# A change to a kernel

A Trainium2 kernel in raw Bass. Each change is traced through the code before it is run; then its result is given, and at the end why.

## The inputs

From the reference program:

~~~python
kernel_name = 'mk_recurrent_d2_jaxref_r8_4bae57'
~~~

The reference program's inputs, by name, type and shape:

~~~text
L0_attn_x: float32 [16, 512, 128]
L0_attn_Wq: float32 [128, 1024]
L0_attn_Wkv: float32 [128, 64]
L0_attn_null_kv: float32 [64]
L0_attn_Wout: float32 [1024, 128]
L0_ffn_w_gate: int32 [384, 128]
L0_ffn_w_up: int32 [384, 128]
L0_ffn_w_down: int32 [128, 384]
L1_attn_W_qkv: float32 [128, 384]
L1_attn_b_qkv: float32 [384]
L1_attn_W_proj: float32 [128, 128]
L1_attn_b_proj: float32 [128]
L1_ffn_Win: float32 [128, 64]
L1_ffn_bin_: float32 [64]
L1_ffn_W1: float32 [64, 16]
L1_ffn_b1: float32 [64, 16]
L1_ffn_W2: float32 [64, 16]
L1_ffn_b2: float32 [64]
L1_ffn_Wout: float32 [64, 128]
L1_ffn_bout: float32 [128]
~~~

## The kernel

This version passes the check below. Parts that the changes do not touch are left out, as marked.

~~~python
import itertools
from contextlib import ExitStack
import numpy as np
import concourse.bass as bass
from concourse import mybir
F32 = mybir.dt.float32
F32R = mybir.dt.float32r
BF16 = mybir.dt.bfloat16
I32 = mybir.dt.int32
ALU = mybir.AluOpType
ACT = mybir.ActivationFunctionType
P = 128
B, T, D = 16, 512, 128
NB = T // P
H = 16
NG = 4
GH = H // NG
D0 = 64
D1 = D // H
HID = 384
NHID = HID // P
M1, IN1 = 64, 16
NE = M1 * IN1 // P
EPS = 1e-5
RING = 8
NEG = -1e30
DEQ = 1.0 / 127.0
RES = {}
# ... lines 29 to 32 left out
    RES[_name] = (_at, _at + _n)
    _at += _n
NRES = _at
STG = {"wq": (0, 1024), "qk": (1024, 2048), "sel": (2048, 3072), "exp": (3072, 4096)}
NSTG = 4096
ST2 = {"nullsel": (0, 1024), "null": (1024, 1088)}
NST2 = 1088
KOFF = (0, 512, 896, 1152)
SPANS = [(slice(P * kb, P * kb + P), slice(P * kb, T), slice(*o)) for kb, o in enumerate(((0, 512), (0, 384), (0, 256), (256, 512)))]
def kw(kb):
    return T - P * kb
def steps(text):
    return [tuple(int(x) if x.isdigit() else x for x in word.split(".")) for word in text.split()]
FIRST = steps("""
# ... lines 47 to 59 left out
BOTH = steps("""
# ... lines 61 to 78 left out
LAST = steps("""
# ... lines 80 to 86 left out
SUMS = 7
LEADS = {"kv": 0, "prep0": 0, "s1": 1, "prep1": 1}
LATE = {stp for stp in LAST}
def flow_order():
    order = [(stp, 0) for stp in FIRST]
    for i in range(1, B):
        order += [(stp, i - (stp in LATE)) for stp in BOTH]
    return order + [(stp, B - 1) for stp in LAST]
# ... lines 95 to 97 left out
        self.banks, self.bank_filled, self.bank_drained = banks, bank_filled, bank_drained
        self.unit, uses, turn = {}, [0] * 8, 0
        self.lead, made = {}, [0, 0]
        for stp, i in order:
# ... lines 102 to 122 left out
    def _plan(self, i, name):
        return self.unit[name[0] if isinstance(name[0], tuple) else name, i]
    def bank(self, i, *name):
        return self.banks[self._plan(i, name)[0]]
    def filled(self, i, *name):
        return self.bank_filled[self._plan(i, name)[0]]
    def drained(self, i, *name):
        return self.bank_drained[self._plan(i, name)[0]]
    def at(self, i):
        return (lambda *name: self.bank(i, *name), lambda *name: self.filled(i, *name), lambda *name: self.drained(i, *name))
    def nth(self, i, *name):
        return self._plan(i, name)[1] + 1
    def after(self, i, *name):
        return self._plan(i, name)[1] + 2
    def distinct(self, i, own, *names):
        last = {}
        for name in names:
            b, k = self.unit[name, i]
            if b != self.unit[own, i][0] and k >= self.unit[last.get(b, name), i][1]:
                last[b] = name
        return last.values()
def two_layers(nc, x_d, res_d, stg_d, st2_d, wout_d, wg_d, wu_d, wd_d, out_d):
    with ExitStack() as ctx:
        def sb(name, shape, dt=F32):
            return ctx.enter_context(nc.sbuf_tensor(name, shape, dt))
        def sem(name):
            return ctx.enter_context(nc.semaphore(name))
        res = sb("res", [P, NRES])
        wq_lead, wq_rest = sb("wq_lead", [P, H // 2, P], F32R), sb("wq_rest", [P, H // 2, P], F32R)
        wgu_lead, wgu_rest = sb("wgu_lead", [P, 2, NHID, P], F32R), sb("wgu_rest", [P, 2, NHID, P], F32R)
        qk_lead, qk_rest = sb("qk_lead", [P, 2, NG, P], F32R), sb("qk_rest", [P, 2, NG, P], F32R)
        sel = sb("sel", [P, H // 2, P], F32R)
        spread = sb("spread", [P, NE, P], F32R)
        wout = sb("wout", [P, H // 2, P])
        wdown = sb("wdown", [P, NHID, P])
        null_out = sb("null_out", [P, P])
        ident_b, maskk_b = sb("ident_b", [P, P], BF16), sb("maskk_b", [P, P], BF16)
        half_neg = sb("half_neg", [P, NB])
# ... lines 161 to 166 left out
        k_lead, k_rest = sb("k_lead", [P, T], F32R), sb("k_rest", [P, 2, T], F32R)
# ... lines 168 to 171 left out
        o0, o1 = sb("o0", [P, H // 2, T]), sb("o1", [P, NG, T])
        probs = sb("probs0", [P, GH, 1280]), sb("probs1", [P, GH, 1280])
        key_sum = sb("key_sum", [P, 2 * GH, 384])
        v1 = sb("v1", [P, NB, H * (D1 + 1) + 32 - (D1 + 1)])
# ... lines 176 to 181 left out
        rt_in = sb("rt_in", [P, NB, P])
        rt_r, rt_f = cut1, sb("rt_f", [P, T])[:]
        gated0, f1 = sb("gated0", [P, T]), sb("f1", [P, T])
# ... lines 185 to 187 left out
        g1 = xf
        rec1 = sb("rec1", [P, 2, H])
        banks = [ctx.enter_context(nc.psum_tensor(f"bank{n}", [P, T], F32)) for n in range(8)]
        stage = probs[0][:].rearrange("p h c -> p (h c)")
        stage2 = o0[:].rearrange("p h c -> p (h c)")
        stage_i = o1[:].rearrange("p h c -> p (h c)").bitcast(I32)
        def R(name):
            return res[:, RES[name][0]:RES[name][1]]
        ident = R("ident")
        counts = {}
        def counting(name, per, step=1, base=0):
            s = sem(name)
            counts[s.name] = per, step, base
            return s
        def count(i, s, n):
            per, step, base = counts[s.name]
            return (i * per + n + base) * step
# ... lines 205 to 209 left out
        rstd_made = counting("rstd0_made", 1), counting("rstd1_made", 1)
# ... lines 211 to 222 left out
        th_made = counting("th0_made", NHID + 1), counting("th1_made", 1)
        dve_chain = sem("dve_chain0"), sem("dve_chain1")
        passed = sem("passed")
        loads, setup_v, setup_p, setup_g, setup_b = sem("loads"), sem("setup_v"), sem("setup_p"), sem("setup_g"), sem("setup_b")
        flow = Flow(flow_order(), banks, bank_filled, bank_drained)
        nth, after = flow.nth, flow.after
        block = ctx.enter_context(nc.Block())
        @block.sync
        def _(sp):
            sp.dma_start(res[:], res_d).then_inc(loads, 16)
            sp.dma_start(stage[:, 0:NSTG], stg_d).then_inc(loads, 16)
            sp.dma_start(stage2[:, 0:NST2], st2_d).then_inc(loads, 16)
            sp.dma_start(wout[:], wout_d.rearrange("(c p) n -> p c n", p=P)).then_inc(loads, 16)
            sp.dma_start(stage_i[:, 0:HID], wg_d).then_inc(loads, 16)
            sp.dma_start(stage_i[:, HID:2 * HID], wu_d).then_inc(loads, 16)
            sp.dma_start(stage_i[:, 2 * HID:3 * HID].rearrange("p (c n) -> p c n", c=NHID),
                         wd_d.rearrange("(c p) n -> p c n", p=P)).then_inc(loads, 16)
            xv = x_d.rearrange("b (n p) d -> b p n d", p=P)
            ov = out_d.rearrange("b (n p) d -> b p n d", p=P)
            sp.dma_start(x_t[:], xv[0]).then_inc(x_loaded, 16)
            for stp, i in flow.order:
                bank, filled, drained = flow.at(i)
                kind = stp[0]
                if kind == "xt" and stp[1] == 0:
                    sp.wait_ge(xn_made[0], count(i, xn_made[0], 1))
                    sp.sem_inc(passed, 1)
                    if i + 1 < B:
                        sp.dma_start(x_t[:], xv[i + 1]).then_inc(x_loaded, 16)
                elif kind == "lt":
                    sp.wait_ge(out_stored, count(i, out_stored, 0))
                    sp.sem_inc(passed, 1)
                    sp.dma_start(x1_t[:], xv[i]).then_inc(x_reloaded, 16)
                elif kind == "prep0":
                    p = stp[1]
                    r, made = 2 * p % RING, q_top[p % 4]
                    rest = q_rest[:, p % 2, :].bitcast(F32)
                    up, low = slice(0, D0), slice(D0, P)
                    sp.wait_ge(lead_made[0], flow.lead[stp, i])
                    sp.sem_inc(passed, 1)
                    sp.dma_start(q_two[up, r, :].bitcast(F32), q_max[up, r, :].bitcast(F32)).then_inc(made, 16)
                    sp.dma_start(q_two[low, r + 1, :].bitcast(F32), q_max[low, r, :].bitcast(F32)).then_inc(made, 16)
                    sp.wait_ge(drained(stp), after(i, stp))
                    sp.sem_inc(passed, 1)
                    sp.dma_start(q_two[low, r, :].bitcast(F32), rest[up]).then_inc(made, 16)
                    sp.dma_start(q_two[up, r + 1, :].bitcast(F32), rest[low]).then_inc(made, 16)
                    sp.dma_start(q_max[low, r + 1, :].bitcast(F32), q_max[low, r, :].bitcast(F32)).then_inc(made, 16)
                elif kind == "mt":
                    layer, g = stp[1:]
                    src = max_t[layer][:, g % 2, :].bitcast(F32)
                    sp.wait_ge(drained(stp), after(i, stp))
                    sp.sem_inc(passed, 1)
                    if layer == 0:
                        for j in range(GH):
                            r, top = (GH * g + j) % RING, (0 if j % 2 else D0)
                            sp.dma_start(q_max[top:top + 2, r, :].bitcast(F32), src[8 * j:8 * j + 8]).then_inc(q_rows, 16)
                    else:
                        for j in range(GH):
                            sp.dma_start(q1_st[32 * j + 24:32 * j + 26, g % 2, :].bitcast(F32),
                                         src[8 * j:8 * j + 8]).then_inc(q1_rows, 16)
                elif kind == "proj":
                    sp.wait_ge(out_made, count(i, out_made, 1))
                    sp.sem_inc(passed, 1)
                    sp.dma_start(ov[i], x1_t[:]).then_inc(out_stored, 16)
            sp.wait_ge(out_stored, 16 * (B + 1))
            sp.wait_ge(x_loaded, 16 * B)
        @block.gpsimd
        def _(pool):
            ones = v1[:, :, 0:H * (D1 + 1)].rearrange("p n (h c) -> p n h c", h=H)[:, :, :, D1]
            for b in range(8):
                pool.sem_inc(bank_drained[b], 1)
            pool.sem_inc(out_stored, 16)
            nc.gpsimd.memset(half_neg[:], -0.5).then_inc(setup_g, 1)
            nc.gpsimd.memset(q_max[:].bitcast(F32), 0.0).then_inc(setup_g, 1)
            nc.gpsimd.memset(k_rest[:].bitcast(F32), 0.0).then_inc(setup_g, 1)
            nc.gpsimd.memset(rt_in[:], 0.0).then_inc(setup_g, 1)
            nc.gpsimd.memset(v1[:], 0.0).then_inc(setup_g, 1)
            pool.wait_ge(setup_g, 5)
            nc.gpsimd.memset(k_rest[D0:D0 + 2, 0, :].bitcast(F32), -1.0).then_inc(setup_g, 1)
            pool.wait_ge(setup_g, 6)
            nc.gpsimd.memset(k_rest[0:2, 1, :].bitcast(F32), -1.0).then_inc(setup_g, 1)
            pool.wait_ge(setup_g, 7)
            nc.gpsimd.memset(ones, 1.0).then_inc(setup_g, 1)
            pool.wait_ge(setup_g, 8)
            def rstd_of(i, layer):
                pool.wait_ge(var_made[layer], count(i, var_made[layer], 1))
                nc.gpsimd.tensor_tensor(rstd[:], var_e[:], half_neg[:], ALU.pow).then_inc(rstd_made[layer], 1)
            def diagonals(pr, u):
                first = pr[:, :, 0:1024].rearrange("p h (n c) -> p h n c", n=2)[:, :, :, 0:P]
                second = pr[:, :, 768:1280].rearrange("p h (n c) -> p h n c", n=2)[:, :, :, P:2 * P]
                return first if u == 1 else second
            def causal(pr):
                for j in range(2):
                    last = nc.gpsimd.affine_select(pr[:, j], pr[:, j], [[0, 2], [1, P]], ALU.is_ge, 0.0, base=0, channel_multiplier=-1)
                return last
            def add_keys(i, h):
                pr, total = probs[0][:, (h - 1) % GH:h % GH + 1, :], key_sum[:, (h - 1) % (2 * GH):h % (2 * GH) + 1, :]
                if h % GH == 1 and (i >= 1 or h >= 2 * GH):
                    pool.wait_ge(probs_used, count(i, probs_used, h // GH - 1))
                pool.wait_ge(selected, count(i, selected, h + 1))
                for n, (kb, wide) in enumerate(((1, 384), (2, 256), (3, 128))):
                    at = KOFF[kb]
                    if n >= 1:
                        pool.wait_ge(keys_added, count(i, keys_added, 3 * (h // 2) + n))
                    nc.gpsimd.tensor_tensor(total[:, :, 384 - wide:384], (pr[:, :, P:T] if n == 0 else total[:, :, 384 - wide:384]),
                                            pr[:, :, at:at + wide], ALU.add).then_inc(keys_added, 1)
            for stp, i in flow.order:
                bank, filled, drained = flow.at(i)
                kind = stp[0]
                if kind == "ln":
                    rstd_of(i, stp[1])
                elif kind == "st" and stp[1] == 0 and stp[2] % 2 == 1 and stp[3] >= 1:
                    h, u = stp[2:]
                    pool.wait_ge(drained(stp), after(i, stp))
                    causal(diagonals(probs[0][:, (h - 1) % GH:h % GH + 1, :], u)).then_inc(selected, 1)
                    if u == 2:
                        add_keys(i, h)
        @block.scalar
        def _(act):
            def copy(out, in_):
                return nc.scalar.activation(out, in_, ACT.Copy)
            act.wait_ge(loads, 16 * 7)
            act.wait_ge(setup_v, 1)
            act.wait_ge(setup_g, 8)
            for stp, i in flow.order:
                bank, filled, drained = flow.at(i)
                kind = stp[0]
# ... lines 349 to 355 left out
                    ps = bank(stp)
                    copy(k_lead[:], ps[:]).then_inc(lead_made[0], 1)
                elif kind == "prep0":
                    act.wait_ge(filled(stp), nth(i, stp))
                    ps = bank(stp)
                    copy(q_max[:, 2 * stp[1] % RING, :], ps[:]).then_inc(lead_made[0], 1)
                elif kind == "prep1":
# ... lines 363 to 373 left out
                elif kind == "mt":
# ... lines 375 to 378 left out
                    if layer == 0:
# ... lines 380 to 382 left out
                        nc.scalar.activation(p_null[:, GH * g:GH * g + GH, :], p_arg[:, GH * g:GH * g + GH, :],
                                                              ACT.Exp, scale=D0 ** -0.5).then_inc(p_null_made, 1)
                elif kind == "st" and stp[1] == 0:
                    h, u = stp[2:]
                    if u == 0 and (i >= 1 or h >= GH):
                        act.wait_ge(probs_used, count(i, probs_used, h // GH))
                    a, b = ((0, 512), (512, 896), (896, 1280))[u]
                    act.wait_ge(filled(stp), nth(i, stp))
                    ps = bank(stp)
                    nc.scalar.activation(probs[0][:, h % GH, a:b], ps[:, 0:b - a], ACT.Exp,
                                         scale=float(D0) ** -0.5).then_inc(drained(stp), 1)
                elif kind == "st":
                    g, u = stp[2:]
# ... lines 396 to 424 left out
                    ps = bank("den")
                    copy(den_s[:], ps[:]).then_inc(drained("den"), 1)
                elif kind == "rt":
                    act.wait_ge(filled(stp), nth(i, stp))
                    ps = bank(stp)
                    copy(rt_r[:], ps[:])
                    copy(rt_f, ps[:]).then_inc(drained(stp), 1)
# ... lines 432 to 459 left out
        @block.vector
        def _(dve):
            v = nc.vector
            dve.wait_ge(loads, 16 * 7)
            n = 0
            def setup(ins):
                nonlocal n
                n += 1
                ins.then_inc(setup_b, 1)
                dve.wait_ge(setup_b, n)
            def stg(name):
                return stage[:, STG[name][0]:STG[name][1]]
            def cut_weights(lead, rest, full):
                setup(v.tensor_copy(lead, full))
                setup(v.tensor_tensor(rest, full, lead.bitcast(F32), ALU.subtract))
            cut_weights(wq_lead[:].rearrange("p h n -> p (h n)"), wq_rest[:].rearrange("p h n -> p (h n)"), stg("wq"))
            cut_weights(qk_lead[:].rearrange("p a g n -> p (a g n)"), qk_rest[:].rearrange("p a g n -> p (a g n)"), stg("qk"))
            setup(v.tensor_copy(sel[:].rearrange("p h n -> p (h n)"), stg("sel")))
            setup(v.tensor_copy(spread[:].rearrange("p h n -> p (h n)"), stg("exp")))
            setup(v.tensor_copy(ident_b[:], ident))
            setup(v.tensor_copy(maskk_b[:], R("maskk")))
            null_row = stage2[:, ST2["null"][0]:ST2["null"][1]]
            for h in range(H):
                setup(v.tensor_tensor(gated0[:, 0:D0], stg("wq")[:, D0 * h:D0 * h + D0], null_row, ALU.mult))
                setup(v.tensor_reduce(R("vs")[:, D0 + h:D0 + h + 1], gated0[:, 0:D0], mybir.AxisListType.X, ALU.add))
            deq = stage[:, 0:3 * HID]
            setup(v.tensor_copy(deq, stage_i[:, 0:3 * HID]))
            setup(v.tensor_scalar(deq, deq, DEQ, None, ALU.mult))
            cut_weights(wgu_lead[:].rearrange("p a c n -> p (a c n)"), wgu_rest[:].rearrange("p a c n -> p (a c n)"),
                        deq[:, 0:2 * HID])
            setup(v.tensor_scalar(wdown[:].rearrange("p c n -> p (c n)"), deq[:, 2 * HID:3 * HID], 0.5, None, ALU.mult))
            dve.wait_ge(setup_p, 1)
            setup(v.tensor_copy(null_out[:], banks[0][:, 0:P]))
            v.tensor_copy(gated0[:, 0:1], ident[:, 0:1]).then_inc(setup_v, 1)
            chained = itertools.count(1), itertools.count(1)
            for stp, i in flow.order:
                bank, filled, drained = flow.at(i)
# ... lines 497 to 517 left out
                        last = v.tensor_scalar(xn[:, n, :], (x_t, x1_t)[layer][:, n, :], mv[:, n, 0:1], rstd[:, n:n + 1],
                                               ALU.subtract, ALU.mult)
                    last.then_inc(xn_made[layer], 1)
                elif kind == "xt":
                    dve.wait_ge(lead_made[stp[1]], flow.lead[stp, i])
                    ps = bank(stp)
                    v.tensor_tensor(x_rest[stp[1]][:], ps[:], x_lead[stp[1]][:].bitcast(F32),
                                    ALU.subtract).then_inc(drained(stp), 1)
                elif kind == "kv":
                    dve.wait_ge(lead_made[0], flow.lead[stp, i])
                    ps = bank(stp)
                    v.tensor_tensor(k_rest[0:D0, 0, :], ps[0:D0, :], k_lead[0:D0, :].bitcast(F32), ALU.subtract)
                    v.tensor_tensor(k_rest[D0:P, 1, :], ps[D0:P, :], k_lead[D0:P, :].bitcast(F32),
                                    ALU.subtract).then_inc(drained(stp), 1)
                elif kind == "vs":
                    dve.wait_ge(filled(stp), nth(i, stp))
                    ps = bank(stp)[:].rearrange("p (n c) -> p n c", n=NB)
                    v.tensor_copy(v0[:], ps[:, :, 0:D0])
                    v.tensor_copy(s_null[:].rearrange("p h n -> p n h"), ps[:, :, D0:D0 + H]).then_inc(drained(stp), 1)
                elif kind == "prep0":
                    p = stp[1]
# ... lines 539 to 543 left out
                elif kind == "prep1":
# ... lines 545 to 547 left out
                    for n, (which, dst) in enumerate((("q", q1_st[:, g % 2, :]), ("k", k1_st[:, g % 2, :]))):
                        dve.wait_ge(lead_made[1], flow.lead[stp, i] - 1 + n)
                        v.scalar_tensor_tensor(dst, bank("prep1", which, g)[:], R("bqk")[:, NG * n + g:NG * n + g + 1],
                                               cut1[:].bitcast(F32), ALU.add, ALU.subtract).then_inc(drained("prep1", which, g), 1)
                elif kind == "sm":
                    layer, n, u = stp[1:]
                    for name, h in [(stp, n)] if layer == 0 else [(stp + (j,), GH * n + j) for j in range(GH)]:
                        dve.wait_ge(filled(name), nth(i, name))
                        ps = bank(name)
                        dve.sem_inc(passed, 1)
# ... lines 558 to 575 left out
                    v.tensor_copy(lead.bitcast(F32R), rm).then_inc(dve_chain[layer], 1)
                    dve.wait_ge(dve_chain[layer], next(chained[layer]))
                    v.tensor_tensor(rest, rm, lead, ALU.subtract).then_inc(parts_made[layer], 1)
                elif kind == "gate":
                    dve.wait_ge(th_made[0], count(i, th_made[0], stp[1] + 1))
                    if stp[1] >= 1:
                        dve.wait_ge(drained("up", stp[1] - 1), after(i, "up", stp[1] - 1))
                    ps = bank(stp)
                    v.scalar_tensor_tensor(hg[:], th[:], 1.0, ps[:], ALU.add, ALU.mult).then_inc(drained(stp), 1)
                elif kind == "up":
                    dve.wait_ge(filled(stp), nth(i, stp))
                    ps = bank(stp)
                    dve.wait_ge(drained("gate", stp[1]), after(i, "gate", stp[1]))
                    v.tensor_tensor(hidden[:, stp[1], :], ps[:], hg[:], ALU.mult).then_inc(drained(stp), 1)
                elif kind == "down":
                    dve.wait_ge(th_made[0], count(i, th_made[0], NHID + 1))
                    ps = bank(stp)
                    v.scalar_tensor_tensor(gated0[:], th[:], 1.0, ps[:], ALU.add, ALU.mult).then_inc(drained(stp), 1)
                elif kind == "lt":
                    dve.wait_ge(filled(stp), nth(i, stp))
                    ps = bank(stp)
                    d = ps[:].rearrange("p (n j c) -> p n j c", n=NB, j=GH)
                    for g in range(NG):
# ... lines 599 to 663 left out
                elif kind == "proj":
# ... lines 665 to 671 left out
                    v.tensor_tensor(x1_t[:].rearrange("p n d -> p (n d)"), x1_t[:].rearrange("p n d -> p (n d)"),
                                    f1[:], ALU.add).then_inc(out_made, 1)
        @block.tensor
        def _(pe):
            mm = nc.tensor.matmul
            pe.wait_ge(loads, 16 * 7)
            for p in range(H // 2):
                last = mm(banks[0][:, 0:P], stage2[:, P * p:P * p + P], wout[:, p, :], start=p == 0, stop=p == H // 2 - 1)
            last.then_inc(setup_p, 1)
            pe.wait_ge(setup_v, 1)
            pe.wait_ge(setup_g, 8)
            def three(ps, w_lead, w_rest, x_l, x_r):
                mm(ps, w_lead, x_l, start=True, stop=False)
                mm(ps, w_rest, x_l, start=False, stop=False)
                return mm(ps, w_lead, x_r, start=False, stop=True)
            def masked(ps, u):
                if u < 2:
                    mm(ps[:, 0:P], maskk_b[:], ident_b[:], start=True, stop=False, skip_group_check=True)
                else:
                    both_diag = ps[:].rearrange("p (n c) -> p n c", n=2)[:, :, 0:P]
                    mm(both_diag, maskk_b[:], ident_b[:].unsqueeze(1).broadcast_to([P, 2, P]), start=True, stop=False,
                       skip_group_check=True)
            def queries(q, qs):
                return q[:, qs] if qs.stop - qs.start > P else q[:, qs].unsqueeze(1).broadcast_to([q.shape[0], 2, P])
            for stp, i in flow.order:
# ... lines 697 to 705 left out
                elif kind == "kv":
# ... lines 707 to 709 left out
                    ps = bank(stp)
                    mm(ps[:], R("wkv"), xf[:], start=True, stop=True).then_inc(filled(stp), 1)
                elif kind == "vs":
                    pe.wait_ge(drained(stp), nth(i, stp))
                    ps = bank(stp)
                    for n in range(NB):
                        last = mm(ps[:, P * n:P * n + P], xf[:, P * n:P * n + P], R("vs"), start=True, stop=True)
                    last.then_inc(filled(stp), 1)
                elif kind == "prep0":
                    h = stp[1]
                    pe.wait_ge(drained(stp), nth(i, stp))
                    three(bank(stp)[:], wq_lead[:, h], wq_rest[:, h], x_lead[0][:], x_rest[0][:]).then_inc(filled(stp), 1)
                elif kind == "prep1":
                    g = stp[1]
# ... lines 724 to 760 left out
                elif kind == "mt":
# ... lines 762 to 764 left out
                    ps = bank(stp)
                    nc.tensor.transpose(ps[0:2 * GH * NB, 0:P], max_parts[layer][:, g % 2, :], ident).then_inc(filled(stp), 1)
                elif kind == "st" and stp[1] == 0:
                    h, u = stp[2:]
                    if h % GH == 0 and u == 0:
                        pe.wait_ge(q_rows, count(i, q_rows, GH * (h // GH + 1)))
                    pe.wait_ge(drained(stp), nth(i, stp))
                    ps = bank(stp)
# ... lines 773 to 792 left out
                                last.then_inc(filled(stp + (j,)), 1)
                elif kind == "gate" or kind == "up":
                    n = 0 if kind == "gate" else 1
                    pe.wait_ge(drained(stp), nth(i, stp))
                    three(bank(stp)[:], wgu_lead[:, n, stp[1]], wgu_rest[:, n, stp[1]], x_lead[0][:],
                          x_rest[0][:]).then_inc(filled(stp), 1)
                elif kind == "down":
# ... lines 800 to 823 left out
                        last.then_inc(filled("av0", p), 1)
                elif kind == "den":
                    g = stp[1]
                    if g == 0:
                        pe.wait_ge(drained("den"), nth(i, "den"))
                    ps = bank("den")
                    pe.wait_ge(keys_added, count(i, keys_added, 3 * GH // 2 * (g + 1)))
# ... lines 831 to 836 left out
                        pe.wait_ge(probs_used, count(i, probs_used, NG))
                        pe.sem_inc(filled("den"), 1)
                elif kind == "lt":
                    pe.wait_ge(drained("den"), after(i, "den"))
                    pe.wait_ge(drained(stp), nth(i, stp))
                    ps = bank(stp)
                    for n in range(NB):
# ... lines 844 to 946 left out
def kernel(L0_attn_x, L0_attn_Wq, L0_attn_Wkv, L0_attn_null_kv, L0_attn_Wout, L0_ffn_w_gate, L0_ffn_w_up, L0_ffn_w_down,
# ... lines 948 to 953 left out
    rows = lambda v: np.broadcast_to(a(v).reshape(1, -1), (P, a(v).size))
    part = np.arange(P)
    ident = np.eye(P, dtype=f)
    maskq = np.zeros((P, T), f)
    maskq[:, T - P:] = np.where(part[None, :] > part[:, None], f(NEG), f(0))
    maskk = np.where(part[None, :] > part[:, None], f(NEG), f(0)).astype(f)
    onehot = np.zeros((P, NG, 32), f)
# ... lines 961 to 965 left out
    sel = np.zeros((P, H // 2, P), f)
    for h in range(H):
        sel[[h, H + h], h // 2, D0 * (h % 2):D0 * (h % 2) + D0] = 1
    spread = np.zeros((P, NE, P), f)
# ... lines 970 to 973 left out
    vs = np.zeros((P, P), f)
    vs[:, 0:D0] = wkv
    nullsel = np.zeros((P, H // 2, P), f)
# ... lines 977 to 980 left out
    qk = np.zeros((D, 2, NG, GH, 32), f)
# ... lines 982 to 1008 left out
    arrays = {
        "x": a(L0_attn_x),
        "res": np.ascontiguousarray(np.concatenate([packed[n] for n in RES], axis=1)),
        "stg": np.ascontiguousarray(np.concatenate([a(L0_attn_Wq), qk.reshape(D, -1), sel.reshape(P, -1), spread.reshape(P, -1)], axis=1)),
        "st2": np.ascontiguousarray(np.concatenate([nullsel.reshape(P, -1), rows(L0_attn_null_kv)], axis=1)),
        "wout": a(L0_attn_Wout),
        "wg": np.ascontiguousarray(a(L0_ffn_w_gate).T),
        "wu": np.ascontiguousarray(a(L0_ffn_w_up).T),
# ... lines 1017 to 1019 left out
    aps = [nc.dram_tensor(f"{n}_dram", v.shape, mybir.dt.from_np(v.dtype), kind="ExternalInput").ap() for n, v in arrays.items()]
    out = nc.dram_tensor("out", (B, T, D), F32, kind="ExternalOutput").ap()
# ... lines 1022 to 1025 left out
~~~

## The check

Each version is built for the chip and then run in the instruction-level simulator with its race detector on. The run must end, and the outputs must be finite and agree with the reference within bounds. A version can fail by a data race, a semaphore race, a deadlock, NaN or inf, wrong values, a read of memory that it has not written, or a refusal by the build. The simulator fills memory that was never written with NaN and refuses most reads of bytes that still belong to an earlier tile. The race detector takes semaphore waits and drains, with what follows from them, as order. Queue order serves between TensorE's matmuls and transposes, except in the row-tile case below; on another engine it does not order a compute instruction's write after an earlier compute instruction's read, whatever the distance. It also counts as data races, when nothing orders them, two engines on one PSUM bank and 32-partition quadrant, reads included; two matmuls from different row tiles of one tiling mode into one bank and quadrant; and two Pool instructions in which different Q7 cores both read or both write the same 16 partitions, the cores being counted from each operand's start partition. A wait on an engine's compute instruction covers its earlier compute instructions. Most reads of SBUF or PSUM bytes last written under another tensor's name are refused, padding included.

## Change 1, to the kernel above

~~~diff
--- before.py
+++ after.py
@@ -33,10 +33,8 @@
     RES[_name] = (_at, _at + _n)
     _at += _n
 NRES = _at
-STG = {"wq": (0, 1024), "qk": (1024, 2048), "sel": (2048, 3072), "exp": (3072, 4096)}
-NSTG = 4096
-ST2 = {"nullsel": (0, 1024), "null": (1024, 1088)}
-NST2 = 1088
+RES0 = RES["onehot"][1]
+STG = {"wq": (0, 1024), "nullsel": (1024, 2048), "qk": (2048, 3072), "sel": (3072, 4096), "exp": (4096, 5120)}
 KOFF = (0, 512, 896, 1152)
 SPANS = [(slice(P * kb, P * kb + P), slice(P * kb, T), slice(*o)) for kb, o in enumerate(((0, 512), (0, 384), (0, 256), (256, 512)))]
 def kw(kb):
@@ -188,11 +186,14 @@
         g1 = xf
         rec1 = sb("rec1", [P, 2, H])
         banks = [ctx.enter_context(nc.psum_tensor(f"bank{n}", [P, T], F32)) for n in range(8)]
-        stage = probs[0][:].rearrange("p h c -> p (h c)")
-        stage2 = o0[:].rearrange("p h c -> p (h c)")
-        stage_i = o1[:].rearrange("p h c -> p (h c)").bitcast(I32)
+        stage = probs[1][:].rearrange("p h c -> p (h c)")
+        scratch = probs[0][:].rearrange("p h c -> p (h c)")
+        stage_o1 = o1[:].rearrange("p h c -> p (h c)")
+        stage_i, null_row = stage_o1.bitcast(I32), stage_o1[:, 3 * HID:3 * HID + D0]
         def R(name):
             return res[:, RES[name][0]:RES[name][1]]
+        def stg(name):
+            return stage[:, STG[name][0]:STG[name][1]]
         ident = R("ident")
         counts = {}
         def counting(name, per, step=1, base=0):
@@ -223,23 +224,24 @@
         th_made = counting("th0_made", NHID + 1), counting("th1_made", 1)
         dve_chain = sem("dve_chain0"), sem("dve_chain1")
         passed = sem("passed")
-        loads, setup_v, setup_p, setup_g, setup_b = sem("loads"), sem("setup_v"), sem("setup_p"), sem("setup_g"), sem("setup_b")
+        setup_p, setup_g, setup_b = sem("setup_p"), sem("setup_g"), sem("setup_b")
+        res0_loaded, wq_loaded, ffn_loaded = sem("res0_loaded"), sem("wq_loaded"), sem("ffn_loaded")
+        null_loaded, late_loaded = sem("null_loaded"), sem("late_loaded")
+        wq_cut, ffn_cut, late_cut = sem("wq_cut"), sem("ffn_cut"), sem("late_cut")
         flow = Flow(flow_order(), banks, bank_filled, bank_drained)
         nth, after = flow.nth, flow.after
         block = ctx.enter_context(nc.Block())
         @block.sync
         def _(sp):
-            sp.dma_start(res[:], res_d).then_inc(loads, 16)
-            sp.dma_start(stage[:, 0:NSTG], stg_d).then_inc(loads, 16)
-            sp.dma_start(stage2[:, 0:NST2], st2_d).then_inc(loads, 16)
-            sp.dma_start(wout[:], wout_d.rearrange("(c p) n -> p c n", p=P)).then_inc(loads, 16)
-            sp.dma_start(stage_i[:, 0:HID], wg_d).then_inc(loads, 16)
-            sp.dma_start(stage_i[:, HID:2 * HID], wu_d).then_inc(loads, 16)
-            sp.dma_start(stage_i[:, 2 * HID:3 * HID].rearrange("p (c n) -> p c n", c=NHID),
-                         wd_d.rearrange("(c p) n -> p c n", p=P)).then_inc(loads, 16)
             xv = x_d.rearrange("b (n p) d -> b p n d", p=P)
             ov = out_d.rearrange("b (n p) d -> b p n d", p=P)
             sp.dma_start(x_t[:], xv[0]).then_inc(x_loaded, 16)
+            sp.dma_start(stage[:, 0:1024], stg_d[:, 0:1024]).then_inc(wq_loaded, 16)
+            sp.dma_start(stage_i[:, 0:HID], wg_d).then_inc(ffn_loaded, 16)
+            sp.dma_start(stage_i[:, HID:2 * HID], wu_d).then_inc(ffn_loaded, 16)
+            sp.dma_start(stage_i[:, 2 * HID:3 * HID].rearrange("p (c n) -> p c n", c=NHID),
+                         wd_d.rearrange("(c p) n -> p c n", p=P)).then_inc(ffn_loaded, 16)
+            sp.dma_start(stage[:, 2048:5120], stg_d[:, 2048:5120]).then_inc(late_loaded, 16)
             for stp, i in flow.order:
                 bank, filled, drained = flow.at(i)
                 kind = stp[0]
@@ -292,17 +294,19 @@
                 pool.sem_inc(bank_drained[b], 1)
             pool.sem_inc(out_stored, 16)
             nc.gpsimd.memset(half_neg[:], -0.5).then_inc(setup_g, 1)
+            nc.gpsimd.memset(k_rest[:].bitcast(F32), 0.0).then_inc(setup_g, 1)
             nc.gpsimd.memset(q_max[:].bitcast(F32), 0.0).then_inc(setup_g, 1)
-            nc.gpsimd.memset(k_rest[:].bitcast(F32), 0.0).then_inc(setup_g, 1)
-            nc.gpsimd.memset(rt_in[:], 0.0).then_inc(setup_g, 1)
-            nc.gpsimd.memset(v1[:], 0.0).then_inc(setup_g, 1)
-            pool.wait_ge(setup_g, 5)
-            nc.gpsimd.memset(k_rest[D0:D0 + 2, 0, :].bitcast(F32), -1.0).then_inc(setup_g, 1)
-            pool.wait_ge(setup_g, 6)
-            nc.gpsimd.memset(k_rest[0:2, 1, :].bitcast(F32), -1.0).then_inc(setup_g, 1)
-            pool.wait_ge(setup_g, 7)
-            nc.gpsimd.memset(ones, 1.0).then_inc(setup_g, 1)
-            pool.wait_ge(setup_g, 8)
+            def constants():
+                pool.wait_ge(setup_g, 3)
+                pool.wait_ge(rstd_made[0], 1)
+                nc.gpsimd.memset(k_rest[D0:D0 + 2, 0, :].bitcast(F32), -1.0).then_inc(setup_g, 1)
+                pool.wait_ge(setup_g, 4)
+                nc.gpsimd.memset(k_rest[0:2, 1, :].bitcast(F32), -1.0).then_inc(setup_g, 1)
+                pool.wait_ge(setup_g, 5)
+                nc.gpsimd.memset(rt_in[:], 0.0).then_inc(setup_g, 1)
+                nc.gpsimd.memset(v1[:], 0.0).then_inc(setup_g, 1)
+                pool.wait_ge(setup_g, 7)
+                nc.gpsimd.memset(ones, 1.0).then_inc(setup_g, 1)
             def rstd_of(i, layer):
                 pool.wait_ge(var_made[layer], count(i, var_made[layer], 1))
                 nc.gpsimd.tensor_tensor(rstd[:], var_e[:], half_neg[:], ALU.pow).then_inc(rstd_made[layer], 1)
@@ -329,7 +333,11 @@
                 bank, filled, drained = flow.at(i)
                 kind = stp[0]
                 if kind == "ln":
+                    if stp[1] == 0 and i == 0:
+                        pool.wait_ge(setup_g, 1)
                     rstd_of(i, stp[1])
+                    if stp[1] == 0 and i == 0:
+                        constants()
                 elif kind == "st" and stp[1] == 0 and stp[2] % 2 == 1 and stp[3] >= 1:
                     h, u = stp[2:]
                     pool.wait_ge(drained(stp), after(i, stp))
@@ -340,9 +348,13 @@
         def _(act):
             def copy(out, in_):
                 return nc.scalar.activation(out, in_, ACT.Copy)
-            act.wait_ge(loads, 16 * 7)
-            act.wait_ge(setup_v, 1)
-            act.wait_ge(setup_g, 8)
+            nc.scalar.dma_start(res[:, 0:RES0], res_d[:, 0:RES0]).then_inc(res0_loaded, 16)
+            nc.scalar.dma_start(null_row, st2_d).then_inc(ffn_loaded, 16)
+            nc.scalar.dma_start(res[:, RES0:NRES], res_d[:, RES0:NRES]).then_inc(late_loaded, 16)
+            nc.scalar.dma_start(stage[:, 1024:2048], stg_d[:, 1024:2048]).then_inc(null_loaded, 16)
+            nc.scalar.dma_start(wout[:], wout_d.rearrange("(c p) n -> p c n", p=P)).then_inc(null_loaded, 16)
+            act.wait_ge(setup_g, 1)
+            nc.scalar.activation(gated0[:, 0:NB], half_neg[:], ACT.Exp)
             for stp, i in flow.order:
                 bank, filled, drained = flow.at(i)
                 kind = stp[0]
@@ -356,6 +368,8 @@
                     ps = bank(stp)
                     copy(k_lead[:], ps[:]).then_inc(lead_made[0], 1)
                 elif kind == "prep0":
+                    if i == 0 and stp[1] == 0:
+                        act.wait_ge(setup_g, 3)
                     act.wait_ge(filled(stp), nth(i, stp))
                     ps = bank(stp)
                     copy(q_max[:, 2 * stp[1] % RING, :], ps[:]).then_inc(lead_made[0], 1)
@@ -384,6 +398,8 @@
                                                               ACT.Exp, scale=D0 ** -0.5).then_inc(p_null_made, 1)
                 elif kind == "st" and stp[1] == 0:
                     h, u = stp[2:]
+                    if i == 0 and h == 0 and u == 0:
+                        act.wait_ge(ffn_cut, 1)
                     if u == 0 and (i >= 1 or h >= GH):
                         act.wait_ge(probs_used, count(i, probs_used, h // GH))
                     a, b = ((0, 512), (512, 896), (896, 1280))[u]
@@ -425,6 +441,8 @@
                     ps = bank("den")
                     copy(den_s[:], ps[:]).then_inc(drained("den"), 1)
                 elif kind == "rt":
+                    if i == 0:
+                        act.wait_ge(late_loaded, 2 * 16)
                     act.wait_ge(filled(stp), nth(i, stp))
                     ps = bank(stp)
                     copy(rt_r[:], ps[:])
@@ -460,37 +478,42 @@
         @block.vector
         def _(dve):
             v = nc.vector
-            dve.wait_ge(loads, 16 * 7)
             n = 0
             def setup(ins):
                 nonlocal n
                 n += 1
                 ins.then_inc(setup_b, 1)
                 dve.wait_ge(setup_b, n)
-            def stg(name):
-                return stage[:, STG[name][0]:STG[name][1]]
             def cut_weights(lead, rest, full):
                 setup(v.tensor_copy(lead, full))
                 setup(v.tensor_tensor(rest, full, lead.bitcast(F32), ALU.subtract))
-            cut_weights(wq_lead[:].rearrange("p h n -> p (h n)"), wq_rest[:].rearrange("p h n -> p (h n)"), stg("wq"))
-            cut_weights(qk_lead[:].rearrange("p a g n -> p (a g n)"), qk_rest[:].rearrange("p a g n -> p (a g n)"), stg("qk"))
-            setup(v.tensor_copy(sel[:].rearrange("p h n -> p (h n)"), stg("sel")))
-            setup(v.tensor_copy(spread[:].rearrange("p h n -> p (h n)"), stg("exp")))
-            setup(v.tensor_copy(ident_b[:], ident))
-            setup(v.tensor_copy(maskk_b[:], R("maskk")))
-            null_row = stage2[:, ST2["null"][0]:ST2["null"][1]]
-            for h in range(H):
-                setup(v.tensor_tensor(gated0[:, 0:D0], stg("wq")[:, D0 * h:D0 * h + D0], null_row, ALU.mult))
-                setup(v.tensor_reduce(R("vs")[:, D0 + h:D0 + h + 1], gated0[:, 0:D0], mybir.AxisListType.X, ALU.add))
-            deq = stage[:, 0:3 * HID]
-            setup(v.tensor_copy(deq, stage_i[:, 0:3 * HID]))
-            setup(v.tensor_scalar(deq, deq, DEQ, None, ALU.mult))
-            cut_weights(wgu_lead[:].rearrange("p a c n -> p (a c n)"), wgu_rest[:].rearrange("p a c n -> p (a c n)"),
-                        deq[:, 0:2 * HID])
-            setup(v.tensor_scalar(wdown[:].rearrange("p c n -> p (c n)"), deq[:, 2 * HID:3 * HID], 0.5, None, ALU.mult))
-            dve.wait_ge(setup_p, 1)
-            setup(v.tensor_copy(null_out[:], banks[0][:, 0:P]))
-            v.tensor_copy(gated0[:, 0:1], ident[:, 0:1]).then_inc(setup_v, 1)
+            def cut_queries():
+                dve.wait_ge(wq_loaded, 16)
+                cut_weights(wq_lead[:].rearrange("p h n -> p (h n)"), wq_rest[:].rearrange("p h n -> p (h n)"), stg("wq"))
+                dve.sem_inc(wq_cut, 1)
+            def cut_ffn():
+                dve.wait_ge(ffn_loaded, 4 * 16)
+                deq = scratch[:, 0:3 * HID]
+                setup(v.tensor_copy(deq, stage_i[:, 0:3 * HID]))
+                setup(v.tensor_scalar(deq, deq, DEQ, None, ALU.mult))
+                cut_weights(wgu_lead[:].rearrange("p a c n -> p (a c n)"), wgu_rest[:].rearrange("p a c n -> p (a c n)"),
+                            deq[:, 0:2 * HID])
+                setup(v.tensor_scalar(wdown[:].rearrange("p c n -> p (c n)"), deq[:, 2 * HID:3 * HID], 0.5, None, ALU.mult))
+                by_null = scratch[:, 2048:2048 + H * D0].rearrange("p (h d) -> p h d", h=H)
+                setup(v.tensor_tensor(by_null, stg("wq").rearrange("p (h d) -> p h d", h=H),
+                                      null_row.unsqueeze(1).broadcast_to([P, H, D0]), ALU.mult))
+                setup(v.tensor_reduce(R("vs")[:, D0:D0 + H], by_null, mybir.AxisListType.X, ALU.add))
+                dve.sem_inc(ffn_cut, 1)
+            def cut_late():
+                dve.wait_ge(late_loaded, 2 * 16)
+                cut_weights(qk_lead[:].rearrange("p a g n -> p (a g n)"), qk_rest[:].rearrange("p a g n -> p (a g n)"), stg("qk"))
+                setup(v.tensor_copy(sel[:].rearrange("p h n -> p (h n)"), stg("sel")))
+                setup(v.tensor_copy(spread[:].rearrange("p h n -> p (h n)"), stg("exp")))
+                setup(v.tensor_copy(ident_b[:], ident))
+                setup(v.tensor_copy(maskk_b[:], R("maskk")))
+                dve.wait_ge(setup_p, 1)
+                setup(v.tensor_copy(null_out[:], banks[SUMS][:, 0:P]))
+                dve.sem_inc(late_cut, 1)
             chained = itertools.count(1), itertools.count(1)
             for stp, i in flow.order:
                 bank, filled, drained = flow.at(i)
@@ -518,17 +541,23 @@
                         last = v.tensor_scalar(xn[:, n, :], (x_t, x1_t)[layer][:, n, :], mv[:, n, 0:1], rstd[:, n:n + 1],
                                                ALU.subtract, ALU.mult)
                     last.then_inc(xn_made[layer], 1)
+                    if layer == 0 and i == 0:
+                        cut_queries()
                 elif kind == "xt":
                     dve.wait_ge(lead_made[stp[1]], flow.lead[stp, i])
                     ps = bank(stp)
                     v.tensor_tensor(x_rest[stp[1]][:], ps[:], x_lead[stp[1]][:].bitcast(F32),
                                     ALU.subtract).then_inc(drained(stp), 1)
                 elif kind == "kv":
+                    if i == 0:
+                        dve.wait_ge(setup_g, 2)
                     dve.wait_ge(lead_made[0], flow.lead[stp, i])
                     ps = bank(stp)
                     v.tensor_tensor(k_rest[0:D0, 0, :], ps[0:D0, :], k_lead[0:D0, :].bitcast(F32), ALU.subtract)
                     v.tensor_tensor(k_rest[D0:P, 1, :], ps[D0:P, :], k_lead[D0:P, :].bitcast(F32),
                                     ALU.subtract).then_inc(drained(stp), 1)
+                    if i == 0:
+                        cut_ffn()
                 elif kind == "vs":
                     dve.wait_ge(filled(stp), nth(i, stp))
                     ps = bank(stp)[:].rearrange("p (n c) -> p n c", n=NB)
@@ -551,6 +580,8 @@
                                                cut1[:].bitcast(F32), ALU.add, ALU.subtract).then_inc(drained("prep1", which, g), 1)
                 elif kind == "sm":
                     layer, n, u = stp[1:]
+                    if i == 0 and stp[1:] == (0, 0, 0):
+                        dve.wait_ge(res0_loaded, 16)
                     for name, h in [(stp, n)] if layer == 0 else [(stp + (j,), GH * n + j) for j in range(GH)]:
                         dve.wait_ge(filled(name), nth(i, name))
                         ps = bank(name)
@@ -576,6 +607,8 @@
                     v.tensor_copy(lead.bitcast(F32R), rm).then_inc(dve_chain[layer], 1)
                     dve.wait_ge(dve_chain[layer], next(chained[layer]))
                     v.tensor_tensor(rest, rm, lead, ALU.subtract).then_inc(parts_made[layer], 1)
+                    if i == 0 and stp == ("max", 0, 0):
+                        cut_late()
                 elif kind == "gate":
                     dve.wait_ge(th_made[0], count(i, th_made[0], stp[1] + 1))
                     if stp[1] >= 1:
@@ -592,6 +625,8 @@
                     ps = bank(stp)
                     v.scalar_tensor_tensor(gated0[:], th[:], 1.0, ps[:], ALU.add, ALU.mult).then_inc(drained(stp), 1)
                 elif kind == "lt":
+                    if i == 0:
+                        dve.wait_ge(setup_g, 8)
                     dve.wait_ge(filled(stp), nth(i, stp))
                     ps = bank(stp)
                     d = ps[:].rearrange("p (n j c) -> p n j c", n=NB, j=GH)
@@ -674,12 +709,12 @@
         @block.tensor
         def _(pe):
             mm = nc.tensor.matmul
-            pe.wait_ge(loads, 16 * 7)
-            for p in range(H // 2):
-                last = mm(banks[0][:, 0:P], stage2[:, P * p:P * p + P], wout[:, p, :], start=p == 0, stop=p == H // 2 - 1)
-            last.then_inc(setup_p, 1)
-            pe.wait_ge(setup_v, 1)
-            pe.wait_ge(setup_g, 8)
+            pe.wait_ge(res0_loaded, 16)
+            def null_product():
+                pe.wait_ge(null_loaded, 2 * 16)
+                for p in range(H // 2):
+                    last = mm(banks[SUMS][:, 0:P], stg("nullsel")[:, P * p:P * p + P], wout[:, p, :], start=p == 0, stop=p == H // 2 - 1)
+                last.then_inc(setup_p, 1)
             def three(ps, w_lead, w_rest, x_l, x_r):
                 mm(ps, w_lead, x_l, start=True, stop=False)
                 mm(ps, w_rest, x_l, start=False, stop=False)
@@ -710,6 +745,8 @@
                     ps = bank(stp)
                     mm(ps[:], R("wkv"), xf[:], start=True, stop=True).then_inc(filled(stp), 1)
                 elif kind == "vs":
+                    if i == 0:
+                        pe.wait_ge(ffn_cut, 1)
                     pe.wait_ge(drained(stp), nth(i, stp))
                     ps = bank(stp)
                     for n in range(NB):
@@ -717,6 +754,10 @@
                     last.then_inc(filled(stp), 1)
                 elif kind == "prep0":
                     h = stp[1]
+                    if i == 0 and h == 0:
+                        pe.wait_ge(wq_cut, 1)
+                    if i == 0 and h == 3:
+                        null_product()
                     pe.wait_ge(drained(stp), nth(i, stp))
                     three(bank(stp)[:], wq_lead[:, h], wq_rest[:, h], x_lead[0][:], x_rest[0][:]).then_inc(filled(stp), 1)
                 elif kind == "prep1":
@@ -766,6 +807,8 @@
                     nc.tensor.transpose(ps[0:2 * GH * NB, 0:P], max_parts[layer][:, g % 2, :], ident).then_inc(filled(stp), 1)
                 elif kind == "st" and stp[1] == 0:
                     h, u = stp[2:]
+                    if i == 0 and h == 0 and u == 0:
+                        pe.wait_ge(setup_g, 8)
                     if h % GH == 0 and u == 0:
                         pe.wait_ge(q_rows, count(i, q_rows, GH * (h // GH + 1)))
                     pe.wait_ge(drained(stp), nth(i, stp))
@@ -793,6 +836,8 @@
                                 last.then_inc(filled(stp + (j,)), 1)
                 elif kind == "gate" or kind == "up":
                     n = 0 if kind == "gate" else 1
+                    if i == 0 and stp == ("gate", 0):
+                        pe.wait_ge(ffn_cut, 1)
                     pe.wait_ge(drained(stp), nth(i, stp))
                     three(bank(stp)[:], wgu_lead[:, n, stp[1]], wgu_rest[:, n, stp[1]], x_lead[0][:],
                           x_rest[0][:]).then_inc(filled(stp), 1)
@@ -824,6 +869,8 @@
                         last.then_inc(filled("av0", p), 1)
                 elif kind == "den":
                     g = stp[1]
+                    if g == 0 and i == 0:
+                        pe.wait_ge(late_cut, 1)
                     if g == 0:
                         pe.wait_ge(drained("den"), nth(i, "den"))
                     ps = bank("den")
@@ -837,6 +884,9 @@
                         pe.wait_ge(probs_used, count(i, probs_used, NG))
                         pe.sem_inc(filled("den"), 1)
                 elif kind == "lt":
+                    if i == 0:
+                        pe.wait_ge(late_loaded, 2 * 16)
+                        pe.wait_ge(setup_g, 8)
                     pe.wait_ge(drained("den"), after(i, "den"))
                     pe.wait_ge(drained(stp), nth(i, stp))
                     ps = bank(stp)
@@ -1009,8 +1059,9 @@
     arrays = {
         "x": a(L0_attn_x),
         "res": np.ascontiguousarray(np.concatenate([packed[n] for n in RES], axis=1)),
-        "stg": np.ascontiguousarray(np.concatenate([a(L0_attn_Wq), qk.reshape(D, -1), sel.reshape(P, -1), spread.reshape(P, -1)], axis=1)),
-        "st2": np.ascontiguousarray(np.concatenate([nullsel.reshape(P, -1), rows(L0_attn_null_kv)], axis=1)),
+        "stg": np.ascontiguousarray(np.concatenate([a(L0_attn_Wq), nullsel.reshape(P, -1), qk.reshape(D, -1), sel.reshape(P, -1),
+                                                    spread.reshape(P, -1)], axis=1)),
+        "st2": np.ascontiguousarray(rows(L0_attn_null_kv)),
         "wout": a(L0_attn_Wout),
         "wg": np.ascontiguousarray(a(L0_ffn_w_gate).T),
         "wu": np.ascontiguousarray(a(L0_ffn_w_up).T),
~~~

### Trace

1. Hunks in order.
 - Constants: `NSTG`, `ST2` and `NST2` go, `RES0` appears, and `STG` gets five slices up to column 5120.
 - Staging: `stage` moves to `probs[1]`, `scratch` is `probs[0]`, and `stage_i` and `null_row` sit in `o1`.
 - Semaphores: `loads` and `setup_v` are replaced by five load semaphores and three cut semaphores.
 - SP: x goes first, then wq, three ffn loads and the late stage.
 - Pool: three memsets first; the others move into `constants()` after the first rstd.
 - ACT: five DMAs, a small Exp into `gated0`, and waits at prep0, st and rt.
 - DVE: setup is split into `cut_queries` (nx), `cut_ffn` (kv) and `cut_late` (max 0 0), with waits at kv, sm and lt.
 - PE: `null_product` goes to bank 7 at prep0 3, with waits at vs, prep0, st, gate, den and lt.
 - Host: `stg` gains nullsel as its second block, and `st2` shrinks to 64 columns.

2. Do shapes and offsets agree? `probs[1]` has 4*1280 = 5120 columns, exactly the end of "exp". The host order is Wq, nullsel, qk, sel, spread, 1024 each, matching `STG`. The DMAs cover 0:1024, 1024:2048 and 2048:5120, so every column has a writer. `null_row` is `o1` columns 1152:1216, beside stage_i 0:1152. `by_null` is scratch 2048:3072, clear of deq 0:1152. These all fit.

3. Do the load semaphores count to their totals? `wq_loaded` has one DMA and is waited at 16. `ffn_loaded` has three from SP plus one from ACT, waited at 64. `late_loaded` has one from each engine, waited at 32. `null_loaded` has two, waited at 32. `res0_loaded` has one, 16. Each wait asks for the full sum, so no partial completion can meet it. The Trainium skill's DMA page warns about exactly such partial counts, and none is used here.

4. `setup_g`: increments are half_neg 1, k_rest 2, q_max 3, the two -1 rows 4 and 5, rt_in 6, v1 7, ones 8. All come from one Pool queue. ACT and Pool wait 1 for half_neg. DVE waits 2 before writing `k_rest` at kv, and the reordering put the k_rest memset second. ACT waits 3 before writing `q_max`. The values match the new order.

5. Pool core overlap: the memset at `k_rest[D0:D0+2...]` starts at partition 64, so its core differs from the full-width one on the same partitions. Before it stand `setup_g` 3 and `pool.wait_ge(rstd_made[0], 1)`, covering all full-width predecessors including the pow. After it `pool.wait_ge(setup_g, 4)` precedes the next memset, and `setup_g` 5 precedes rt_in. `ones` overlaps the v1 memset and waits 7. Closed.

6. Does a -1 memset race with DVE's kv writes? DVE writes `k_rest[0:D0, 0]` and `k_rest[D0:P, 1]`, while Pool writes partitions 64:66 of slice 0 and 0:2 of slice 1. The bytes are disjoint. PE reads them whole at st, after `pe.wait_ge(setup_g, 8)`. Whether sm on PE reads those rows earlier is in left-out lines. Before mt, `q_max[low, r]` holds the odd head's lead, so a full-height product would mix it with the -1 rows; a half-height read is the natural one. This stays a residual risk.

7. The removed `loads` wait: who reads `res` now? PE waits `res0_loaded` before everything, covering ident, wkv and vs if they lie before `RES0`. DVE writes `R("vs")[:, D0:D0+H]` in `cut_ffn` without its own res0 wait. At kv it first waits `lead_made[0]`, raised by ACT after PE filled the bank, and PE waited `res0_loaded`. Order follows, provided vs precedes onehot's end; the name list is left out. DVE's sm adds its own wait. maskk is read in `cut_late` after `late_loaded`. PE's masked scores seem to belong to layer 1, since Pool's `causal` masks layer 0 probabilities; layer 1 follows den's `late_cut` wait.

8. `cut_ffn`: deq is copied from int32 into `probs[0]`, with `setup` waiting after each instruction. The product takes [P,16,64] times a broadcast null_row, both SBUF and starting at partition 0. The reduce along X gives [P,16], matching 16 columns. The former loop computed the same sums per head. The first ACT writer of `probs[0]` waits `ffn_cut`; PE's vs and gate wait it too.

9. `probs[1]` reuse: readers are DVE (wq, qk, sel, exp) and PE (nullsel). ACT overwrites it in layer 1, after copying `den`, which PE fills after `late_cut`. PE's own nullsel read was ordered with DVE by `setup_p`, before `late_cut`. `o1` is read in `cut_ffn` and rewritten later, first as `hidden` at DVE's `up`. The `probs[1]` reuse is closed by that chain.

10. `gated0` warm-up: ACT reads half_neg after `setup_g` 1 and writes `gated0[:, 0:4]`. DVE's visible write is at down, after `th_made[0]`, a later ACT increment, which covers the earlier activation. An ln step using gated0 as scratch is not visible.

11. Bank 7: `null_product` writes `banks[SUMS]` with start at p 0 and stop at 7. DVE reads it after `setup_p`, then raises `late_cut`. PE's first den waits `late_cut`. Is another unit in bank 7 between prep0 3 and that den? The Flow constructor is left out; the name SUMS and the den guard indicate a dedicated bank.

12. Can `cut_late` deadlock? DVE stops after max 0 0 until `setup_p`, so PE must reach prep0 3 without a later DVE drain. Max 0 0 needs heads 0 to 3, hence prep0 0 and 1. The q ring holds eight heads, exactly prep0 0 to 3, so an early prep0 3 is plausible. `parts_made` is incremented before `cut_late`, so mt 0 0 does not block. The order text is left out, and no printed line shows a cycle.

13. Other new waits: wq_cut is raised at ln, before prep0. ffn_cut is raised at kv, ahead of vs if vs follows kv. setup_g 8 depends only on Pool's first rstd, which needs DVE's ln. None of these needs its waiter. Each `sem_inc` on DVE follows a `setup` wait on the last instruction, so it cannot fire early.

14. v1 and rt_in: DVE waits `setup_g` 8 at lt before writing, and PE waits it at lt. ACT's later readers or writers follow PE's filled at rt. wout is read later by PE, which already waited `null_loaded`. `null_out` is covered by `late_cut`.

15. Weighing: every printed move has a matching wait. The riskiest new access is the bank 7 product, closed by `pe.wait_ge(late_cut, 1)` before den. Next come the possible cycle at `dve.wait_ge(setup_p, 1)` and a possible early `k_rest` read in sm, both resting on unseen lines. The forecast is a pass.

Verdict before the run: it passes the check (chance of passing: 77 in 100).

### Result

The version deadlocked.

~~~text
DeadlockException: Deadlock detected!
simulate(): machine quiescent with 19 timeline(s) still parked — deadlock:
  core 0 I-18445: parked on SemWait { wait: SyncWait { sync_type: semaphore, id: 108, ant_name: Some("bank0_drained"), wait_mode: sem_ge_imm, wait_value: Some(2), wait_reg: None }, receive_overhead_ns: 12 }
  core 0 I-2151: parked on SemWait { wait: SyncWait { sync_type: semaphore, id: 109, ant_name: Some("bank1_drained"), wait_mode: sem_ge_imm, wait_value: Some(7), wait_reg: None }, receive_overhead_ns: 35 }
  core 0 I-3823: parked on SemWait { wait: SyncWait { sync_type: semaphore, id: 101, ant_name: Some("bank1_filled"), wait_mode: sem_ge_imm, wait_value: Some(1), wait_reg: None }, receive_overhead_ns: 8 }
[cut]
~~~

## Trying a fix

The printed part of the cut message parks three instructions: one waits for `bank0_drained` 2, one for `bank1_drained` 7, one for `bank1_filled` 1. The engines are not named; likely PE, Pool and ACT, all starved by a DVE that never drains the first `xt`. `setup` counts in `n` of the vector function through `nonlocal n`, and the step loop reuses that name. Just above `cut_queries()`, `xn[:, n, :]` is likely looped over NB = 4, leaving `n` at 3. The change calls `cut_queries()` right there: its first `setup` raises `setup_b` to 1 but waits for 4, and only DVE's own later `setup` calls, held behind that wait, raise it further. Formerly all setup preceded the loop. `cut_ffn` and `cut_late` share the slip. The counter needs its own name, inside `setup`, which mends all three callers.

~~~diff
--- before.py
+++ after.py
@@ -479,10 +479,10 @@
         def _(dve):
             v = nc.vector
-            n = 0
+            setup_count = 0
             def setup(ins):
-                nonlocal n
-                n += 1
+                nonlocal setup_count
+                setup_count += 1
                 ins.then_inc(setup_b, 1)
-                dve.wait_ge(setup_b, n)
+                dve.wait_ge(setup_b, setup_count)
             def cut_weights(lead, rest, full):
                 setup(v.tensor_copy(lead, full))
~~~

Each `setup` now waits for exactly the number of increments issued so far, whatever the step loops do with `n`, so `cut_queries` ends and `xt` is drained. No semaphore, byte or wait is added. What remains is what the first fault hid: the wait for `setup_p` in `cut_late` against the place of `prep0` 3, `ffn_cut` before `vs`, and the use of bank 7. These rest on left-out order lines, so a pass is likely but not sure. Chance of passing: 77 in 100.

The patched version passed the check.

The run confirms the cause: with `setup_count` apart from `n`, the version passes, so the order worries the forecast named did not come true in this check. The patched version was not run on a chip. The patch cures the fault and gives up nothing of the change; it adds no wait. That the `xn` loop leaves `n` at 3 rests on left-out lines, and which engines were parked rests on a cut message that does not name them; the try called both likely.

## Why change 1 failed

A `nonlocal` counter is the enclosing function's own variable, so each emitted `dve.wait_ge(setup_b, n)` carries whatever value the Python name holds when the call is made. That is a rule of the code that writes the instructions. Before change 1 every `setup` call ran ahead of the flow loop, and nothing rebound the name between two calls. By the code the emitted wait can never be met, so a chip would hang as well (not run). The Trainium skill's hang page lists unsatisfiable semaphore waits as a usual cause.

The trace in hindsight. Step 8 took "`setup` waiting after each instruction" as given, and step 13 built on it: "Each `sem_inc` on DVE follows a `setup` wait on the last instruction". The value of that wait was never computed. Step 13's "wq_cut is raised at ln, before prep0" and "ffn_cut is raised at kv" are false, since DVE never gets past the first `setup` wait. Its "None of these needs its waiter" is no error: the `setup_b` wait is not one of these, it is simply never met. Step 15's "every printed move has a matching wait" did not ask whether each wait can be met, and its forecast of a pass fails there.

The printed code was enough to raise the suspicion. The code just above `cut_queries()` indexes `xn[:, n, :]`, and prep1 has `for n, (which, dst) in enumerate(...)` in the same function, which alone shows the name being rebound.

Step 12 looked for a deadlock at `dve.wait_ge(setup_p, 1)`, which DVE never reaches. The patched version keeps that wait, so it is no fault. The sums in steps 2, 3 and 4 recount correctly.

To carry over. When setup code with a build-time `nonlocal` counter is moved into a loop of the enclosing function, check whether that loop rebinds the counter's name, and compute the first emitted wait value against the increments issued so far.
